# Moving the scan residual from TensorE and ScalarE to VectorE, and reordering the Vector stream around it

A Trainium2 kernel in raw Bass, reviewed for correctness before it was run.

## The reference

~~~python
import numpy as np
import jax
import jax.numpy as jnp
def _softmax(x, axis=-1):
    return jax.nn.softmax(x, axis=axis)
def _gelu(x):
    return jax.nn.gelu(x, approximate=True)
def _silu(x):
    return jax.nn.silu(x)
def _sigmoid(x):
    return jax.nn.sigmoid(x)
def _layernorm(x, axis=-1, eps=1e-05):
    m = jnp.mean(x, axis=axis, keepdims=True)
    v = jnp.var(x, axis=axis, keepdims=True)
    return (x - m) / jnp.sqrt(v + eps)
def _scatter_add(tgt, idx, src, axis=0):
    return tgt.at[idx].add(src)
def _segment_sum(src, seg, n):
    return jax.ops.segment_sum(src, seg, n)
kernel_name = 'mk_vit_tower_d1_tok_img256_r4_248e32'
def setup_inputs(seed: int=0):
    np.random.seed(seed)
    _w = jnp.asarray
    def _rec_inputs():
        import jax
        import jax.numpy as jnp
        _rk = jax.random.key(seed)
        x = -0.000125008 + 0.999885 * jax.random.normal(jax.random.fold_in(_rk, 1), (32, 64, 64, 64), jnp.float32)
        return x
    x = _rec_inputs()
    def _L0_tok_setup():
        import jax, jax.numpy as jnp
        import numpy as np
        B, C, H, W = (32, 64, 64, 64)
        STRIDE, HEADS = (4, 8)
        def _ln(x, w, b):
            mu = x.mean(-1, keepdims=True)
            var = ((x - mu) ** 2).mean(-1, keepdims=True)
            return (x - mu) * jax.lax.rsqrt(var + 1e-05) * w + b
        key = jax.random.key(seed)
        ks = jax.random.split(key, 4)
        return {'features': jax.random.normal(ks[0], (B, C, H, W), dtype=jnp.float32), 'ln_q_w': jnp.ones((C,), jnp.float32), 'ln_q_b': jnp.zeros((C,), jnp.float32), 'Wq': jax.random.normal(ks[1], (C, C), dtype=jnp.float32) * 0.02, 'ln_kv_w': jnp.ones((C,), jnp.float32), 'ln_kv_b': jnp.zeros((C,), jnp.float32), 'Wkv': jax.random.normal(ks[2], (2 * C, C), dtype=jnp.float32) * 0.02, 'proj_w': jax.random.normal(ks[3], (C, C), dtype=jnp.float32) * 0.02, 'proj_b': jnp.zeros((C,), jnp.float32), 'conv_stride': STRIDE, 'num_heads': HEADS}
    _L0_tok_all = _L0_tok_setup()
    _L0_tok_in = {k: v for k, v in _L0_tok_all.items() if k in ('ln_q_w', 'ln_q_b', 'Wq', 'ln_kv_w', 'ln_kv_b', 'Wkv', 'proj_w', 'proj_b')}
    del _L0_tok_all
    def _L0_attn_setup():
        import jax, jax.numpy as jnp
        import numpy as np
        from jax import lax
        def _scan_combine(c1, c2):
            a1, b1 = c1
            a2, b2 = c2
            return (a1 * a2, a2 * b1 + b2)
        key = jax.random.key(seed)
        ks = jax.random.split(key, 6)
        B, L, Cin, N, Cout = (4, 1024, 64, 128, 64)
        s = 0.02
        return {'x': jax.random.normal(ks[0], (B, L, Cin), dtype=jnp.float32), 'Wx': jax.random.normal(ks[1], (Cin, N), dtype=jnp.float32) * s, 'bx': jnp.zeros((N,), dtype=jnp.float32), 'Wbc': jax.random.normal(ks[2], (Cin, 2 * N), dtype=jnp.float32) * s, 'bbc': jnp.zeros((2 * N,), dtype=jnp.float32), 'Wd': jax.random.normal(ks[3], (Cin, N), dtype=jnp.float32) * s, 'bd': jnp.zeros((N,), dtype=jnp.float32), 'Wy': jax.random.normal(ks[4], (N, Cout), dtype=jnp.float32) * s, 'by': jnp.zeros((Cout,), dtype=jnp.float32)}
    _L0_attn_all = _L0_attn_setup()
    _L0_attn_in = {k: v for k, v in _L0_attn_all.items() if k in ('Wx', 'bx', 'Wbc', 'bbc', 'Wd', 'bd', 'Wy', 'by')}
    del _L0_attn_all
    def _L0_ffn_setup():
        import jax, jax.numpy as jnp
        import numpy as np
        INPUT_WIDTH = 64
        DEPTH = 7
        OUTPUT_WIDTH = 64
        N_NODES = 2 ** (DEPTH + 1) - 1
        key = jax.random.key(seed)
        k_x, k_w1, k_w2 = jax.random.split(key, 3)
        init1 = 1.0 / np.sqrt(INPUT_WIDTH)
        x = jax.random.normal(k_x, (2, 256, INPUT_WIDTH), dtype=jnp.float32)
        w1s = jax.random.uniform(k_w1, (N_NODES, INPUT_WIDTH), jnp.float32, -init1, init1)
        b1s = jnp.zeros((N_NODES,), jnp.float32)
        w2s = jax.random.uniform(k_w2, (N_NODES, INPUT_WIDTH, OUTPUT_WIDTH), jnp.float32, -init1, init1)
        b2s = jnp.zeros((N_NODES, OUTPUT_WIDTH), jnp.float32)
        return {'x': x, 'w1s': w1s, 'b1s': b1s, 'w2s': w2s, 'b2s': b2s}
    _L0_ffn_all = _L0_ffn_setup()
    _L0_ffn_in = {k: v for k, v in _L0_ffn_all.items() if k in ('w1s', 'b1s', 'w2s', 'b2s')}
    del _L0_ffn_all
    return {'x': x, 'L0_tok_ln_q_w': _L0_tok_in['ln_q_w'], 'L0_tok_ln_q_b': _L0_tok_in['ln_q_b'], 'L0_tok_Wq': _L0_tok_in['Wq'], 'L0_tok_ln_kv_w': _L0_tok_in['ln_kv_w'], 'L0_tok_ln_kv_b': _L0_tok_in['ln_kv_b'], 'L0_tok_Wkv': _L0_tok_in['Wkv'], 'L0_tok_proj_w': _L0_tok_in['proj_w'], 'L0_tok_proj_b': _L0_tok_in['proj_b'], 'L0_attn_Wx': _L0_attn_in['Wx'], 'L0_attn_bx': _L0_attn_in['bx'], 'L0_attn_Wbc': _L0_attn_in['Wbc'], 'L0_attn_bbc': _L0_attn_in['bbc'], 'L0_attn_Wd': _L0_attn_in['Wd'], 'L0_attn_bd': _L0_attn_in['bd'], 'L0_attn_Wy': _L0_attn_in['Wy'], 'L0_attn_by': _L0_attn_in['by'], 'L0_ffn_w1s': _L0_ffn_in['w1s'], 'L0_ffn_b1s': _L0_ffn_in['b1s'], 'L0_ffn_w2s': _L0_ffn_in['w2s'], 'L0_ffn_b2s': _L0_ffn_in['b2s']}
def reference(x, L0_tok_ln_q_w, L0_tok_ln_q_b, L0_tok_Wq, L0_tok_ln_kv_w, L0_tok_ln_kv_b, L0_tok_Wkv, L0_tok_proj_w, L0_tok_proj_b, L0_attn_Wx, L0_attn_bx, L0_attn_Wbc, L0_attn_bbc, L0_attn_Wd, L0_attn_bd, L0_attn_Wy, L0_attn_by, L0_ffn_w1s, L0_ffn_b1s, L0_ffn_w2s, L0_ffn_b2s):
    import jax
    import jax.numpy as jnp
    def _L0_tok_ref(features, ln_q_w, ln_q_b, Wq, ln_kv_w, ln_kv_b, Wkv, proj_w, proj_b, conv_stride, num_heads):
        import jax, jax.numpy as jnp
        import numpy as np
        B, C, H, W = (32, 64, 64, 64)
        STRIDE, HEADS = (4, 8)
        def _ln(x, w, b):
            mu = x.mean(-1, keepdims=True)
            var = ((x - mu) ** 2).mean(-1, keepdims=True)
            return (x - mu) * jax.lax.rsqrt(var + 1e-05) * w + b
        s = conv_stride
        b, c, hh, ww = features.shape
        h, w = (hh // s, ww // s)
        hw, n, d = (h * w, s * s, c // num_heads)
        scale = c ** (-0.5)
        x = features.reshape(b, c, h, s, w, s)
        reduce_feats = x.mean((3, 5)).reshape(b, c, hw).transpose(0, 2, 1)
        unf = x.transpose(0, 1, 2, 4, 3, 5).reshape(b, c, hw, n).transpose(0, 2, 3, 1)
        q = _ln(reduce_feats, ln_q_w, ln_q_b) @ Wq.T
        q = q.reshape(b, hw, num_heads, d).transpose(0, 2, 1, 3)
        kv = _ln(unf, ln_kv_w, ln_kv_b) @ Wkv.T
        kv = kv.reshape(b, hw, n, 2, num_heads, d).transpose(3, 0, 4, 1, 2, 5)
        k, v = (kv[0], kv[1])
        attn = jax.nn.softmax(jnp.einsum('bhpd,bhpnd->bhpn', q * scale, k), axis=-1)
        aggre = jnp.einsum('bhpn,bhpnd->bhpd', attn, v)
        aggre = aggre.transpose(0, 2, 1, 3).reshape(b, hw, c)
        return reduce_feats + aggre @ proj_w.T + proj_b
    def _L0_attn_ref(x, Wx, bx, Wbc, bbc, Wd, bd, Wy, by):
        import jax, jax.numpy as jnp
        import numpy as np
        from jax import lax
        def _scan_combine(c1, c2):
            a1, b1 = c1
            a2, b2 = c2
            return (a1 * a2, a2 * b1 + b2)
        x_proj = x @ Wx + bx
        BC = x @ Wbc + bbc
        delta = x @ Wd + bd
        Bm, C = jnp.split(BC, 2, axis=-1)
        A_bar = jnp.exp(-jax.nn.softplus(delta))
        B_bar = (1.0 - A_bar) * Bm
        u = B_bar * x_proj
        _, h = lax.associative_scan(_scan_combine, (A_bar, u), axis=1)
        y = C * h
        return y @ Wy + by
    def _L0_ffn_ref(x, w1s, b1s, w2s, b2s):
        import jax, jax.numpy as jnp
        import numpy as np
        INPUT_WIDTH = 64
        DEPTH = 7
        OUTPUT_WIDTH = 64
        N_NODES = 2 ** (DEPTH + 1) - 1
        B, S, D = x.shape
        flat_x = x.reshape(B * S, D)
        T = flat_x.shape[0]
        current = jnp.zeros((T,), dtype=jnp.int32)
        all_nodes = []
        all_logits = []
        for _ in range(DEPTH + 1):
            all_nodes.append(current)
            score = jnp.einsum('td,td->t', flat_x, w1s[current]) + b1s[current]
            all_logits.append(score)
            choice = ((jnp.sign(score) + 1.0) / 2.0).astype(jnp.int32)
            current = current * 2 + choice + 1
        logits = jnp.stack(all_logits, axis=1)
        path_weights = jax.nn.gelu(jnp.abs(logits), approximate=False)
        out = jnp.zeros((T, OUTPUT_WIDTH), dtype=x.dtype)
        for i in range(DEPTH + 1):
            nodes_i = all_nodes[i]
            t_i = jnp.einsum('td,tdo->to', flat_x, w2s[nodes_i]) + b2s[nodes_i]
            out = out + t_i * path_weights[:, i][:, None]
        return out.reshape(B, S, OUTPUT_WIDTH)
    h = _L0_tok_ref(x, L0_tok_ln_q_w, L0_tok_ln_q_b, L0_tok_Wq, L0_tok_ln_kv_w, L0_tok_ln_kv_b, L0_tok_Wkv, L0_tok_proj_w, L0_tok_proj_b, 4, 8)
    h = h + _L0_attn_ref(_layernorm(h, axis=-1), L0_attn_Wx, L0_attn_bx, L0_attn_Wbc, L0_attn_bbc, L0_attn_Wd, L0_attn_bd, L0_attn_Wy, L0_attn_by)
    h = h + _L0_ffn_ref(_layernorm(h, axis=-1), L0_ffn_w1s, L0_ffn_b1s, L0_ffn_w2s, L0_ffn_b2s)
    return h
_drawn_inputs = setup_inputs
def setup_inputs(seed=0):
    import zlib
    import numpy as np
    out = dict(_drawn_inputs(seed))
    spreads = {'L0_tok_ln_q_w': (1.0, 0.6),
     'L0_tok_ln_q_b': (0.0, 2.0),
     'L0_tok_ln_kv_w': (1.0, 0.2),
     'L0_tok_ln_kv_b': (0.0, 0.1),
     'L0_tok_proj_b': (0.0, 0.1),
     'L0_attn_bx': (0.0, 0.1),
     'L0_attn_bbc': (0.0, 0.1),
     'L0_attn_bd': (0.0, 0.8),
     'L0_attn_by': (0.0, 0.1),
     'L0_ffn_b1s': (0.0, 0.1),
     'L0_ffn_b2s': (0.0, 0.1)}
    factors = {'L0_attn_Wd': 3.392, 'L0_tok_Wq': 2.701}
    for name, (base, spread) in spreads.items():
        noise = np.random.default_rng([zlib.crc32(name.encode()), seed]).standard_normal(out[name].shape)
        drawn = base * np.exp(spread * noise) if base else spread * noise
        out[name] = jnp.asarray(drawn.astype(out[name].dtype))
    for name, factor in factors.items():
        out[name] = (out[name] * factor).astype(out[name].dtype)
    return out
~~~

## The kernel before

This version passed the check below.

Parts that the change does not touch are left out, as marked.

~~~python
import numpy as np
import concourse.bass as bass
from concourse import mybir
from contextlib import ExitStack
F32 = mybir.dt.float32
F32R = mybir.dt.float32r
ALU = mybir.AluOpType
ACT = mybir.ActivationFunctionType
AX = mybir.AxisListType
P = 128
B, C, HW = 32, 64, 64
S = 4
TH = HW // S
TOK = TH * TH
NP = S * S
HEADS = 8
HD = C // HEADS
PIX = HW * HW
TILES = B // 2
CH = 512
NCH = PIX // CH
ORDER = [0, 4, 2, 6, 1, 5, 3, 7]
EPS = 1e-5
NX = 3
N_ST = 128
DELTA_TOP = 80.0
BF16 = mybir.dt.bfloat16
def front(nc, ctx, banks, x):
# ... lines 29 to 49 left out
    f["proj"] = banks.enter_context(nc.psum_tensor("s_proj", [P, 2, CH], F32))
    for n in ("delta", "ln2"):
        f["bank_" + n] = banks.enter_context(nc.psum_tensor("s_" + n, [P, CH], F32))
    for n in ("zeroed loaded negated parts mask centred2 squared2 var2 ln2 rstd2 norm2 proj_bx proj_c proj_d "
              "below_top exp_delta softplus decayed one_minus gated driven scanned gated_y").split():
        f["is_" + n] = ctx.enter_context(nc.semaphore("r_" + n))
    return f
FRONT_LOADS, ZEROED = 16 * 12, 5
def half(b):
    return slice(C * b, C * b + C)
def tokenizer(nc, ctx, A, h1, avg, cen, x, f):
    def sb(name, shape, dt=F32):
        return ctx.enter_context(nc.sbuf_tensor(name, shape, dt))
    def bank(name):
        return ctx.enter_context(nc.psum_tensor(name, [P, CH], F32))
    def sem(name):
        return ctx.enter_context(nc.semaphore(name))
# ... lines 67 to 100 left out
    b_a = ctx.enter_context(nc.psum_tensor("b_a", [P, 2, CH], F32))
# ... lines 102 to 109 left out
    LOADS, CENTRED, SELECTED, MASKS, FOLDED = 16 * 6, 8, 28, 33, 7
    zeroed, loaded, masks, scaled, prod, folded, x_top, top_pooled = (sem(n) for n in
        ("w_zeroed", "w_loaded", "w_masks", "w_scaled", "w_prod", "w_folded", "x_top", "top_pooled"))
    TOP = PIX // 2
# ... lines 114 to 200 left out
    LO, HI = slice(0, C), slice(C, P)
# ... lines 202 to 209 left out
    def _(sp):
# ... lines 211 to 219 left out
        for b in range(2):
            sp.dma_start(f["w_p"][half(b), :, :], w).then_inc(loaded, 16)
        sp.dma_start(f["b_p"][:, 0:4], A["scan_biases"]).then_inc(loaded, 16)
        for b in range(2):
            sp.dma_start(f["b_p"][half(b), 4:5], A["L0_attn_by"].rearrange("(c o) -> c o", o=1)).then_inc(loaded, 16)
        sp.dma_start(f["w_y"][:, :], A["L0_attn_Wy"]).then_inc(loaded, 16)
        sp.wait_ge(f["is_zeroed"], ZEROED)
        slot_free(sp, TILES - 2)
        for b in range(2):
            sp.dma_start(f["w_d"][half(b), b, :], w[:, 3, :]).then_inc(loaded, 16)
        for b in range(2):
            sp.dma_start(f["b1"][C * b:C * b + 3, 0:NODES], A["b1r"].broadcast_to([3, NODES])).then_inc(loaded, 16)
            sp.dma_start(f["w1"][half(b), 0:NODES], A["w1T"]).then_inc(loaded, 16)
    @block.scalar
    def _(act):
# ... lines 235 to 251 left out
        def pool_bias(t):
            if not live(t):
                return
            act.wait_ge(done["pooled"], t + 1)
            a.activation(h1[:, TOK * t:TOK * t + TOK], rs2[:, 0:TOK], ACT.Identity, scale=1.0 / NP, bias=vec[:, 7:8]).then_inc(done["pooled_biased"], 1)
        def q_mean(t):
            if not live(t):
# ... lines 259 to 263 left out
        def q_ln(t):
            if not live(t):
                return
            act.wait_ge(done["q_var"], t + 1)
            a.activation(rq[:, :], rq[:, :], ACT.Ln, bias=eps[:, :]).then_inc(done["q_ln"], 1)
        def q_rstd(t):
            if not live(t):
# ... lines 271 to 273 left out
        def q_final(t):
# ... lines 275 to 281 left out
            a.activation(q4[:, t % 2, :, :].rearrange("p h (w s) -> p (h w) s", s=S),
                         qs[:, :].rearrange("p (n s) -> p n s", s=1).broadcast_to([P, TOK, S]),
                         ACT.Identity, bias=vec[:, 5:6]).then_inc(done["q_ready"], 1)
        def kv_mean(t):
            if not live(t):
# ... lines 287 to 296 left out
        def kv_ln(t):
            if not live(t):
                return
            act.wait_ge(done["kv_clamped"], t + 1)
            a.activation(rkv[:, :], rkv[:, :], ACT.Ln, bias=eps[:, :]).then_inc(done["kv_ln"], 1)
        def kv_rstd(t):
            if not live(t):
# ... lines 304 to 322 left out
        for i, w in ((0, 0), (1, 2), (2, 2)):
            a.activation(w_sc[:, i, :], w_ld[:, i, :], ACT.Identity, scale=vec[:, w:w + 1]).then_inc(scaled, 1)
        act.wait_ge(x_top, 16)
        act.wait_ge(zeroed, 3)
# ... lines 327 to 354 left out
        act.wait_ge(f["is_var2"], 1)
        a.activation(r2[:, :], b_l2[:, TOK:2 * TOK], ACT.Ln, bias=eps2[:, :]).then_inc(f["is_ln2"], 1)
        act.wait_ge(f["is_ln2"], 1)
        a.activation(r2[:, :], r2[:, :], ACT.Exp, scale=-0.5).then_inc(f["is_rstd2"], 1)
        act.wait_ge(f["is_negated"], 1)
        act.wait_ge(f["is_proj_d"], 1)
        a.activation(mag[:, :], b_d[:, :], ACT.Relu, scale=-1.0, bias=f["top_d"][:, :]).then_inc(f["is_below_top"], 1)
        act.wait_ge(f["is_below_top"], 1)
        a.activation(mag[:, :], mag[:, :], ACT.Exp, scale=-1.0, bias=f["top"][:, :]).then_inc(f["is_exp_delta"], 1)
        act.wait_ge(f["is_exp_delta"], 1)
        a.activation(mag[:, :], mag[:, :], ACT.Ln, bias=1.0).then_inc(f["is_softplus"], 1)
        act.wait_ge(f["is_softplus"], 1)
        a.activation(f["decay"][:, 0, :], mag[:, :], ACT.Exp, scale=-1.0).then_inc(f["is_decayed"], 1)
        act.wait_ge(f["is_centred2"], 2)
        a.activation(sq2[:, :], b_l2[:, 0:TOK], ACT.Square).then_inc(f["is_squared2"], 1)
        act.wait_ge(f["is_decayed"], 1)
        a.activation(f["om"][:, 0, :], f["decay"][:, 0, :], ACT.Identity, scale=-1.0, bias=1.0).then_inc(f["is_one_minus"], 1)
        act.wait_ge(f["is_var2"], 2)
        act.wait_ge(f["is_norm2"], 1)
        a.activation(r2[:, :], b_l2[:, TOK:2 * TOK], ACT.Ln, bias=eps2[:, :]).then_inc(f["is_ln2"], 1)
        act.wait_ge(f["is_ln2"], 2)
        a.activation(r2[:, :], r2[:, :], ACT.Exp, scale=-0.5).then_inc(f["is_rstd2"], 1)
# ... lines 377 to 453 left out
    def _(v):
# ... lines 455 to 570 left out
        def delta_limit():
            v.wait_ge(f["is_loaded"], FRONT_LOADS)
            d.tensor_scalar(f["top_d"][:, :], f["b_p"][:, 3:4], -1.0, DELTA_TOP, ALU.mult, ALU.add).then_inc(f["is_negated"], 1)
        def bias_parts(first):
            b1, rest, part, sel, total, parts = (f[n] for n in "b1 b1_rest b1_part b1_sel b1_sum is_parts".split())
# ... lines 576 to 597 left out
        def scan_first():
            om, decay, drive, states, y, b_p = (f[n] for n in "om decay drive states y b_p".split())
            v.wait_ge(f["is_proj_bx"], 1)
            v.wait_ge(f["is_one_minus"], 1)
            d.scalar_tensor_tensor(two(om[:, 0, :]), b_p2[:, :, 0:TOK], b_p[:, 1:2], two(om[:, 0, :]), ALU.add, ALU.mult).then_inc(f["is_gated"], 1)
            v.wait_ge(f["is_gated"], 1)
            d.scalar_tensor_tensor(two(drive[:, :]), b_p2[:, :, TOK:2 * TOK], b_p[:, 0:1], two(om[:, 0, :]), ALU.add, ALU.mult).then_inc(f["is_driven"], 1)
            v.wait_ge(f["is_driven"], 1)
            v.wait_ge(f["is_decayed"], 1)
# ... lines 607 to 610 left out
            v.wait_ge(f["is_proj_c"], 1)
            d.scalar_tensor_tensor(two(y[:, :]), b_p2[:, :, 0:TOK], b_p[:, 2:3], two(states[:, :]), ALU.add, ALU.mult).then_inc(f["is_gated_y"], 1)
        for t in range(TILES + 4):
            first = t == TILES + 2
# ... lines 615 to 651 left out
    def _(pe):
# ... lines 653 to 742 left out
        def centre_first(i):
            if i > 0:
                pe.wait_ge(f["is_norm2"], i)
            else:
                pe.wait_ge(done["v_copied"], NCH * TILES)
                pe.wait_ge(done["h1_ready"], 3)
            mm(b_l2[:, 0:TOK], cen[:, :], h1[:, TOK * i:TOK * i + TOK], start=True, stop=True).then_inc(f["is_centred2"], 1)
        def variance_first(i):
            pe.wait_ge(f["is_squared2"], i + 1)
# ... lines 752 to 811 left out
NODES = 255
LEVELS = 8
NT = TILES * 4
ROW = 144
UNITS = 12
GRP = 32
BLK = 128
TOKENS = B * TOK
NBLK = (TOKENS + GRP * (BLK - 1)) // BLK
NBLK += -NBLK % 8
X0, P0, H0, ID0 = 0, 64, 76, 140
KT = 7
REG = TOKENS // BLK + 1
SPARE = GRP * REG
CHN, QC = TILES // 2, 8
EARLY_CHUNKS = CHN - 2
EARLY = 16
LATE = NBLK - EARLY
def scan_and_route(nc, ctx, banks, A, h1, avg, cen, f, wt, gid, row0, ident, rows_d):
    def sb(name, shape, dt=F32):
        return ctx.enter_context(nc.sbuf_tensor("r_" + name, shape, dt))
    def sem(name):
        return ctx.enter_context(nc.semaphore("r_" + name))
# ... lines 835 to 856 left out
    def bank(name, n=1):
        return banks.enter_context(nc.psum_tensor("s_" + name, [P, n, CH], F32))
# ... lines 859 to 863 left out
    below_top, exp_delta, softplus, decayed, one_minus, gated, driven, scanned, gated_y = (f["is_" + n] for n in
        "below_top exp_delta softplus decayed one_minus gated driven scanned gated_y".split())
    centred3, squared3, var3, ln3, rstd3, norm3 = (sem(n + "3") for n in "centred squared var ln rstd norm".split())
    y_out, h2_ready = sem("y_out"), sem("h2_ready")
    h_rows, h_kept, x_rows, x_kept, logits, logits_kept = (sem(n) for n in "h_rows h_kept x_rows x_kept logits logits_kept".split())
    chosen, magnitudes, grouped, hot_ready, ranked, ranks_used, rank_hot, slotted, slots_ready, weights, steps, tables_ready = (sem(n) for n in
        "chosen magnitudes grouped hot_ready ranked ranks_used rank_hot slotted slots_ready weights steps tables_ready".split())
    table_part, table_sum = sem("table_part"), sem("table_sum")
    COUNTED, FLOORED, LEADS, ENDED = (1, 5), (2, 6), 7, (4, 10)
    COLUMN, SUMMED, ROWS_READY = (1, 4), (2, 5), (3, 6)
    scattered = [sem(f"scattered{q}") for q in range(2)]
    block = ctx.enter_context(nc.Block(no_gpsimd_drain=True))
    CONST_LN, CONST_ROUTE, CONST_ALL, CONST_TABLE = 2, 9, 13, 21
    COUNT, ENDS, LEAD = (slice(448 + i, 449 + i) for i in range(3))
# ... lines 878 to 881 left out
    def _(sp):
        n = 0
        def ld(dst, src):
            nonlocal n
            sp.dma_start(dst, src).then_inc(table, 16)
            n += 16
        sp.wait_ge(consts, CONST_ALL)
        spare = rows_d[SPARE * BLK:SPARE * BLK + BLK, :]
        sp.dma_start(spare, fill[:, :]).then_inc(filled, 16)
        w2 = A["w2T"]
        for l in range(6):
            k, side = l // 2, l % 2
            n0, cn = 2 ** l - 1, 2 ** l
            if l == 5:
                ld(wt[half(side), :, k, :], w2[:, n0:n0 + cn, :])
                continue
            r = GRP // cn
            for v in range(cn):
                ld(wt[half(side), v * r:(v + 1) * r, k, :], w2[:, n0 + v:n0 + v + 1, :].broadcast_to([C, r, C]))
        for side in range(2):
            ld(wt[half(side), :, 3, :], w2[:, 63:127, :].rearrange("d (g u) o -> d g u o", u=2)[:, :, side, :])
            for m in range(2):
                ld(wt[half(side), :, 4 + m, :], w2[:, 127:255, :].rearrange("d (g u) o -> d g u o", u=4)[:, :, 2 * m + side, :])
        b2 = A["L0_ffn_b2s"]
        for l in range(6):
# ... lines 907 to 923 left out
    def _(pool):
        g = nc.gpsimd
        n = [0]
        def step(ins):
            ins.then_inc(consts, 1)
            n[0] += 1
            pool.wait_ge(consts, n[0])
        step(g.memset(ident[:, :], 0.0))
        step(g.affine_select(out=ident[:, :], in_=ident[:, :], compare_op=ALU.not_equal, fill=1.0, base=0, pattern=[[-1, P]], channel_multiplier=1))
        step(g.memset(hot[:, QC, :], 0.0))
        step(g.iota(group_no[:, :], pattern=[[1, GRP]], base=0, channel_multiplier=0, allow_small_or_imprecise_dtypes=True))
# ... lines 935 to 980 left out
        def scatter(c, k):
# ... lines 982 to 987 left out
            if c < EARLY_CHUNKS - 1:
# ... lines 989 to 994 left out
                if k == 4:
                    pool.wait_ge(h2_ready, 2 * (c + 2) + 2)
                if k == 5:
                    pool.wait_ge(logits_kept, 4 * (c + 2) + 1)
# ... lines 999 to 1009 left out
    def _(act):
# ... lines 1011 to 1019 left out
        def log_var2(c, k):
# ... lines 1021 to 1024 left out
            if i > 0:
                act.wait_ge(norm2, i)
            a.activation(r2[:, :], b_l2[:, TOK:2 * TOK], ACT.Ln, bias=eps[:, :]).then_inc(ln2, 1)
        def recip_std2(c, k):
            if not live(c):
# ... lines 1030 to 1032 left out
        def delta_kept(c, k):
# ... lines 1034 to 1037 left out
            if i > 0:
                act.wait_ge(decayed, i)
            a.activation(mag[:, :], b_d[:, :], ACT.Relu, scale=-1.0, bias=top_d[:, :]).then_inc(below_top, 1)
        def delta_exp(c, k):
            if not live(c):
                return
            act.wait_ge(below_top, 2 * c + k + 1)
            a.activation(mag[:, :], mag[:, :], ACT.Exp, scale=-1.0, bias=top[:, :]).then_inc(exp_delta, 1)
        def soft_plus(c, k):
            if not live(c):
                return
            act.wait_ge(exp_delta, 2 * c + k + 1)
            a.activation(mag[:, :], mag[:, :], ACT.Ln, bias=1.0).then_inc(softplus, 1)
        def decay_exp(c, k):
            if not live(c):
                return
            i = 2 * c + k
            act.wait_ge(softplus, i + 1)
            if i > 1:
                act.wait_ge(scanned, 2 * (i - 1))
            a.activation(decay[:, i % 2, :], mag[:, :], ACT.Exp, scale=-1.0).then_inc(decayed, 1)
        def complement(c, k):
            if not live(c):
                return
            i = 2 * c + k
            act.wait_ge(decayed, i + 1)
            if i > 1:
                act.wait_ge(driven, i - 1)
            a.activation(om[:, i % 2, :], decay[:, i % 2, :], ACT.Identity, scale=-1.0, bias=1.0).then_inc(one_minus, 1)
        def residual(c, k):
            if not live(c):
                return
            i = 2 * c + k
            act.wait_ge(y_out, i + 1)
            if i > 1:
                act.wait_ge(h_rows, i - 1)
                act.wait_ge(centred3, i - 1)
            a.activation(h2[:, i % 2, :], b_p2[:, 0, TOK:2 * TOK], ACT.Identity, bias=b_p[:, 4:5]).then_inc(h2_ready, 1)
        def square3(c, k):
            if not live(c):
                return
            i = 2 * c + k
            act.wait_ge(centred3, i + 1)
            if i > 0:
                act.wait_ge(var3, i)
            a.activation(sq3[:, :], b_l3[:, 0:TOK], ACT.Square).then_inc(squared3, 1)
        def log_var3(c, k):
            if not live(c):
                return
            i = 2 * c + k
            act.wait_ge(var3, i + 1)
            if i > 0:
                act.wait_ge(norm3, i)
            a.activation(r3[:, :], b_l3[:, TOK:2 * TOK], ACT.Ln, bias=eps[:, :]).then_inc(ln3, 1)
        def recip_std3(c, k):
            if not live(c):
                return
            act.wait_ge(ln3, 2 * c + k + 1)
            a.activation(r3[:, :], r3[:, :], ACT.Exp, scale=-0.5).then_inc(rstd3, 1)
        def turned_rows(c, k, at):
            return pay[:, c % 2, 4 * k:4 * k + 4, at:at + C].rearrange("p (b f) c -> p f b c", b=2)
        def keep_h(c, k):
            if not live(c):
                return
            act.wait_ge(h_rows, 2 * c + k + 1)
            if c > 1:
                act.wait_ge(scattered[c % 2], 16 * QC * (c // 2))
# ... lines 1105 to 1118 left out
            n = 4 * k + 2 * b
            a.activation(lg[:, c % 2, n:n + 2, :], b_g[:, b, :].rearrange("p (f n) -> p f n", f=2), ACT.Copy).then_inc(logits_kept, 1)
        def path_mags(c):
            if not live(c):
                return
            q = c % 2
            act.wait_ge(chosen, 14 * c + 14)
            if c > 1:
                act.wait_ge(scattered[c % 2], 16 * QC * (c // 2))
                act.wait_ge(weights, 9 * (c - 1))
            a.activation(pay[:, q, :, P0:P0 + 6], lg[:, q, :, 0:6], ACT.Abs).then_inc(magnitudes, 1)
            a.activation(pw[:, q, :, :], lg[:, q, :, 6:8], ACT.Abs).then_inc(magnitudes, 1)
        for t in range(2, CHN + 3):
            recip_std3(t - 3, 1)
            delta_kept(t - 2, 1)
            log_var2(t - 1, 0)
            delta_exp(t - 2, 1)
            recip_std2(t - 1, 0)
            soft_plus(t - 2, 1)
            keep_logits(t - 3, 1, 1)
            keep_logits(t - 3, 1, 0)
            residual(t - 2, 0)
            decay_exp(t - 2, 1)
            complement(t - 2, 1)
            keep_h(t - 3, 0)
            delta_kept(t - 1, 0)
            square3(t - 2, 0)
            keep_x(t - 3, 0)
            square2(t - 1, 1)
            log_var3(t - 2, 0)
            keep_h(t - 3, 1)
            recip_std3(t - 2, 0)
            delta_exp(t - 1, 0)
            soft_plus(t - 1, 0)
            log_var2(t - 1, 1)
            decay_exp(t - 1, 0)
            residual(t - 2, 1)
            recip_std2(t - 1, 1)
            complement(t - 1, 0)
            keep_x(t - 3, 1)
            keep_logits(t - 2, 0, 0)
            square3(t - 2, 1)
            keep_logits(t - 2, 0, 1)
            if t - 3 < CHN - 1:
                path_mags(t - 3)
            square2(t, 0)
            log_var3(t - 2, 1)
        late["path_mags"] = lambda: path_mags(CHN - 1)
    @block.vector
    def _(v):
        d = nc.vector
        two = lambda a: a.rearrange("p (b t) -> p b t", b=2)
        def normalise2(c, k):
            if not live(c):
                return
            i = 2 * c + k
            v.wait_ge(rstd2, i + 1)
            if i > 1:
# ... lines 1177 to 1179 left out
        def gate(c, k):
# ... lines 1181 to 1184 left out
            v.wait_ge(one_minus, i + 1)
            d.scalar_tensor_tensor(two(om[:, i % 2, :]), b_p2[:, :, 0:TOK], b_p[:, 1:2], two(om[:, i % 2, :]), ALU.add, ALU.mult).then_inc(gated, 1)
        def drive_in(c, k):
            if not live(c):
                return
            i = 2 * c + k
            v.wait_ge(gated, i + 1)
            d.scalar_tensor_tensor(two(drive[:, :]), b_p2[:, :, TOK:2 * TOK], b_p[:, 0:1], two(om[:, i % 2, :]), ALU.add, ALU.mult).then_inc(driven, 1)
        def scan(c, k):
            if not live(c):
                return
            i = 2 * c + k
            v.wait_ge(driven, i + 1)
            v.wait_ge(decayed, i + 1)
            for b in range(2):
                s = slice(TOK * b, TOK * b + TOK)
                d.tensor_tensor_scan(states[:, s], decay[:, i % 2, s], drive[:, s], 0.0, ALU.mult, ALU.add).then_inc(scanned, 1)
        def gate_y(c, k):
            if not live(c):
                return
            i = 2 * c + k
            v.wait_ge(scanned, 2 * i + 2)
            v.wait_ge(proj_c, i + 1)
            if i > 0:
                v.wait_ge(y_out, i)
            d.scalar_tensor_tensor(two(y[:, :]), b_p2[:, :, 0:TOK], b_p[:, 2:3], two(states[:, :]), ALU.add, ALU.mult).then_inc(gated_y, 1)
        def normalise3(c, k):
            if not live(c):
                return
            i = 2 * c + k
            v.wait_ge(rstd3, i + 1)
            if i > 1:
                v.wait_ge(x_rows, i - 1)
                v.wait_ge(logits, i - 1)
            d.tensor_tensor(xn3[:, i % 2, :], b_l3[:, 0:TOK], r3[:, :], ALU.mult).then_inc(norm3, 1)
        def level(c, l):
            q, s = c % 2, 2 ** (LEVELS - 1 - l) - 1
            if l < 5:
                d.tensor_scalar(bits[:, q, l, :], lg[:, q, :, l], 0.0, float(2 ** (4 - l)), ALU.is_gt, ALU.mult).then_inc(chosen, 1)
            else:
                d.tensor_scalar(bits[:, q, l, :], lg[:, q, :, l], 0.0, None, ALU.is_gt).then_inc(chosen, 1)
            v.wait_ge(chosen, 14 * c + 2 * l + 1)
            d.copy_predicated(lg[:, q, :, l + 1:l + 1 + s], bits[:, q, l, :].rearrange("p (n o) -> p n o", o=1).broadcast_to([P, QC, s]).bitcast(U32),
                              lg[:, q, :, l + 1 + s:l + 1 + 2 * s]).then_inc(chosen, 1)
            v.wait_ge(chosen, 14 * c + 2 * l + 2)
        def choose_top(c):
            if not live(c):
                return
            v.wait_ge(logits_kept, 4 * c + 4)
            if c > 1:
                v.wait_ge(weights, 9 * (c - 1))
            level(c, 0)
        def choose_rest(c):
            if not live(c):
                return
            for l in range(1, LEVELS - 1):
                level(c, l)
        def one_hot(c):
            if not live(c):
                return
            q = c % 2
            d.tensor_reduce(grp[:, :], bits[:, q, 0:5, :].rearrange("p l n -> p n l"), AX.X, ALU.add).then_inc(grouped, 1)
            v.wait_ge(grouped, c + 1)
            if c == 0:
                v.wait_ge(consts, CONST_ROUTE)
            else:
                v.wait_ge(ranked, c)
            d.tensor_tensor(hot[:, 0:QC, :], grp[:, :].rearrange("p (n o) -> p n o", o=1).broadcast_to([P, QC, GRP]),
                            group_no[:, :].rearrange("p (o g) -> p o g", o=1).broadcast_to([P, QC, GRP]), ALU.is_equal).then_inc(hot_ready, 1)
        def slots(c):
            if not live(c):
                return
            q = c % 2
            v.wait_ge(ranked, c + 1)
            d.tensor_tensor(rank[:, :, :], b_t[:, 0:QC * GRP].rearrange("p (n g) -> p n g", g=GRP),
                            base[:, q, :].rearrange("p (o g) -> p o g", o=1).broadcast_to([P, QC, GRP]), ALU.add).then_inc(ranks_used, 1)
            d.tensor_tensor(base[:, 1 - q, :], b_t[:, QC * GRP:(QC + 1) * GRP], base[:, q, :], ALU.add).then_inc(ranks_used, 1)
            v.wait_ge(ranks_used, 2 * c + 2)
            d.tensor_tensor(rank[:, :, :], rank[:, :, :], hot[:, 0:QC, :], ALU.mult).then_inc(rank_hot, 1)
# ... lines 1264 to 1297 left out
            step(d.tensor_scalar(count_i[:, :], rest[:, :], float(BLK - 1), None, ALU.add))
            step(d.tensor_scalar(count_i[:, :], count_i[:, :], BLK.bit_length() - 1, None, ALU.logical_shift_right))
            d.tensor_copy(blocks[:, :], count_i[:, :]).then_inc(table_part, 1)
            v.wait_ge(table_part, FLOORED[1])
            step(d.scalar_tensor_tensor(lead[:, :], blocks[:, :], -float(BLK), b_t[0:GRP, COUNT], ALU.mult, ALU.add))
            d.tensor_scalar(lead[:, :], lead[:, :], float(BLK - 1), None, ALU.add).then_inc(table_part, 1)
        def ends_late():
            v.wait_ge(table_sum, ROWS_READY[0])
            d.tensor_scalar(free_blocks[:, :], blocks[:, :], -1.0, float(REG), ALU.mult, ALU.add).then_inc(table_part, 1)
            v.wait_ge(table_sum, SUMMED[1])
            step(d.tensor_copy(block_end[:, :], b_t[0:GRP, ENDS]))
            d.tensor_scalar(ended[:, :], block_no[:, :], block_end[:, :], None, ALU.is_ge).then_inc(table_part, 1)
            d.tensor_copy(lead_step[:, :], b_t[0:GRP, LEAD]).then_inc(table_part, 1)
        def table_late():
            v.wait_ge(table_sum, ROWS_READY[1])
            d.tensor_scalar(gid[0:1, EARLY:NBLK], b_t[0:1, 0:LATE], float(GRP - 1), None, ALU.min).then_inc(tables_ready, 1)
            step(d.tensor_copy(lead_row[:, :], b_t[0:1, 2 * LATE:3 * LATE]))
            step(d.tensor_tensor(at_block[:, :], b_t[0:1, LATE:2 * LATE], block_no[0:1, :], ALU.add))
            step(d.tensor_scalar(at_block[:, :], at_block[:, :], float(SPARE), None, ALU.min))
            d.scalar_tensor_tensor(row0[0:1, EARLY:NBLK], at_block[:, :], float(BLK), lead_row[:, :], ALU.mult, ALU.add).then_inc(tables_ready, 1)
        normalise2(1, 0)
        gate(0, 1)
        for t in range(2, CHN + 3):
            early = t == EARLY_CHUNKS + 3
            drive_in(t - 2, 1)
            scan(t - 2, 1)
            gate_y(t - 2, 1)
            normalise3(t - 2, 0)
            if early:
                floor_early()
            choose_rest(t - 3)
            normalise2(t - 1, 1)
            gate(t - 1, 0)
            one_hot(t - 3)
            if early:
                ends_early()
            drive_in(t - 1, 0)
            scan(t - 1, 0)
            normalise3(t - 2, 1)
            gate_y(t - 1, 0)
            if t - 3 < CHN - 1:
                slots(t - 3)
            if t - 3 == EARLY_CHUNKS - 1:
                count_rows()
            if early:
                table_early()
            normalise2(t, 0)
            choose_top(t - 2)
            gate(t - 1, 1)
        late["slots"] = lambda: slots(CHN - 1)
        late["count_rows"], late["floor"], late["ends"], late["table"] = count_rows, floor_late, ends_late, table_late
    @block.tensor
    def _(pe):
        mm = nc.tensor.matmul
        def centre2(c, k):
            if not live(c):
                return
            i = 2 * c + k
            if i > 0:
                pe.wait_ge(norm2, i)
            mm(b_l2[:, 0:TOK], cen[:, :], h1[:, TOK * i:TOK * i + TOK], start=True, stop=True).then_inc(centred2, 1)
        def spread2(c, k):
            if not live(c):
                return
            pe.wait_ge(squared2, 2 * c + k + 1)
            mm(b_l2[:, TOK:2 * TOK], avg[:, :], sq2[:, :], start=True, stop=True).then_inc(var2, 1)
        def project_bx(c, k):
            if not live(c):
                return
            i = 2 * c + k
            pe.wait_ge(norm2, i + 1)
            if i > 0:
                pe.wait_ge(h2_ready, i)
            for at, kind in ((0, 1), (TOK, 0)):
                for b in range(2):
                    j = mm(b_p2[:, b, at:at + TOK], w_p[half(b), kind, :], xn2[half(b), i % 2, :], start=True, stop=True)
            j.then_inc(proj_bx, 1)
        def project_c(c, k):
            if not live(c):
                return
            i = 2 * c + k
            pe.wait_ge(driven, i + 1)
            for b in range(2):
                j = mm(b_p2[:, b, 0:TOK], w_p[half(b), 2, :], xn2[half(b), i % 2, :], start=True, stop=True)
            j.then_inc(proj_c, 1)
        def project_d(c, k):
            if not live(c):
                return
            i = 2 * c + k
            pe.wait_ge(norm2, i + 1)
            if i > 0:
                pe.wait_ge(below_top, i)
            for b in range(2):
                j = mm(b_d[:, TOK * b:TOK * b + TOK], w_d[:, b, :], xn2[:, i % 2, :], start=True, stop=True)
            j.then_inc(proj_d, 1)
        def project_y(c, k):
            if not live(c):
                return
            pe.wait_ge(gated_y, 2 * c + k + 1)
            if 2 * c + k == 0:
                pe.wait_ge(consts, CONST_LN)
            i = 2 * c + k
            for b in range(2):
                mm(b_p2[half(b), 0, TOK:2 * TOK], w_y[:, :], y[:, TOK * b:TOK * b + TOK], start=True, stop=False)
            mm(b_p2[:, 0, TOK:2 * TOK], ident[:, :], h1[:, TOK * i:TOK * i + TOK], start=False, stop=True).then_inc(y_out, 1)
        def turn_h(c, k):
            if not live(c):
                return
            i = 2 * c + k
            pe.wait_ge(h2_ready, i + 1)
            if i == 0:
                pe.wait_ge(consts, CONST_LN)
            if k == 1:
                pe.wait_ge(x_kept, i)
            else:
                pe.wait_ge(ranks_used, 2 * c)
            for f in range(2):
                j = nc.tensor.transpose(b_t[:, P * f:P * f + P], h2[:, i % 2, P * f:P * f + P], ident[:, :])
            j.then_inc(h_rows, 1)
        def turn_x(c, k):
            if not live(c):
                return
            i = 2 * c + k
            pe.wait_ge(norm3, i + 1)
            pe.wait_ge(h_kept, i + 1)
            for f in range(2):
                j = nc.tensor.transpose(b_t[:, P * f:P * f + P], xn3[:, i % 2, P * f:P * f + P], ident[:, :])
            j.then_inc(x_rows, 1)
        def centre3(c, k):
            if not live(c):
                return
            i = 2 * c + k
            pe.wait_ge(h2_ready, i + 1)
            if i > 0:
                pe.wait_ge(norm3, i)
            mm(b_l3[:, 0:TOK], cen[:, :], h2[:, i % 2, :], start=True, stop=True).then_inc(centred3, 1)
        def spread3(c, k):
            if not live(c):
# ... lines 1436 to 1438 left out
        def score(c, k):
# ... lines 1440 to 1445 left out
            else:
                pe.wait_ge(parts, 10)
                pe.wait_ge(consts, CONST_ROUTE)
            for f in range(2):
                for b in range(2):
                    mm(b_g[:, b, 256 * f:256 * f + 256], xn3[half(b), i % 2, P * f:P * f + P], w1[half(b), :], start=True, stop=False)
                for b in range(2):
                    j = mm(b_g[:, b, 256 * f:256 * f + 256], one[half(b), :], b1_sum[half(b), :], start=False, stop=True)
            j.then_inc(logits, 1)
        def ranks(c):
# ... lines 1456 to 1460 left out
            n = (QC + 1) * GRP
            mm(b_t[:, 0:n], tri[:, :], flat, start=True, stop=False)
            for s in range(1, QC + 1):
                j = mm(b_t[:, GRP * s:n], one[:, :], flat[:, 0:n - GRP * s], start=False, stop=s == QC)
            j.then_inc(ranked, 1)
        def turn_count(last, bank):
            pe.wait_ge(table_part, COUNTED[last])
            if not last:
                pe.wait_ge(consts, CONST_TABLE)
                pe.wait_ge(below_top, 2 * CHN)
            else:
# ... lines 1472 to 1484 left out
        def rows_late():
            pe.wait_ge(table_part, ENDED[1])
            mm(b_t[0:1, 0:LATE], ones[:, 0:1], ended[:, :], start=True, stop=True)
            mm(b_t[0:1, LATE:2 * LATE], free_blocks[:, :], ended[:, :], start=True, stop=True)
            mm(b_t[0:1, 2 * LATE:3 * LATE], lead_step[:, :], ended[:, :], start=True, stop=False)
            mm(b_t[0:1, 2 * LATE:3 * LATE], lead[0:1, 0:1], ones[0:1, :], start=False, stop=True).then_inc(table_sum, 1)
        spread2(1, 0)
        project_y(0, 0)
# ... lines 1493 to 1526 left out
        late["turn_count"], late["sum"], late["rows"] = lambda: turn_count(1, b_t), sum_late, rows_late
    scan_done = {"b_p2": (h2_ready, 2 * CHN), "b_d": (tables_ready, 2), "b_l2": (norm2, 2 * CHN), "b_g": (logits_kept, 4 * CHN), "b_l3": (norm3, 2 * CHN)}
    return block, (tables_ready, scattered, table, table_loads[0], late, scan_done, (b_p2, b_d, b_l2, b_g, b_l3))
def mix_blocks(nc, ctx, block, routed, wt, gid, row0, ident, rows_d, out_d):
    def sb(name, shape, dt=F32):
        return ctx.enter_context(nc.sbuf_tensor(name, shape, dt))
    def sem(name):
        return ctx.enter_context(nc.semaphore(name))
    ROWS, RING = 16, 4
    PAIRS, TURN = NBLK // 2, ROWS // 2
    TURNS, PEELED = NBLK // ROWS, 2
# ... lines 1538 to 1542 left out
    orow = sb("orow", [P, ROWS, C])
    tables_ready, scattered, table, table_loads, late, scan_done, (b_p2, b_d, b_l2, b_g, b_l3) = routed
    turned = [[b_p2[:, 0, :], b_p2[:, 1, :]], [b_d, b_l2]]
    ob = [b_g[:, i, :] for i in range(2)]
    rb = b_l3
# ... lines 1548 to 1658 left out
    def _(pe):
        mm = nc.tensor.matmul
        def step(k, j):
# ... lines 1662 to 1669 left out
            for h in range(2):
                if there(m):
# ... lines 1672 to 1682 left out
                    pe.wait_ge(weighed, m + 1)
                    nc.tensor.transpose(turned[h][1][:, 2 * P:3 * P], rows[:, i, 16:ROW], ident[:, :]).then_inc(turned_b, 1)
            if there(m - 1):
                i = (2 * j - 2) % RING
# ... lines 1687 to 1695 left out
            if there(m - 2):
                pe.wait_ge(mixed_kept, m - 1)
                if due(m - 2):
                    pe.wait_ge(back_kept, m - 2)
                nc.tensor.transpose(rb[:, 0:P], oT[:, j % 2, :], ident[:, :]).then_inc(back, 1)
        for signal, n in scan_done.values():
            pe.wait_ge(signal, n)
        steps_of(pe, step, 2)
    @block.gpsimd
    def _(pool):
        for b in range(NBLK):
# ... lines 1707 to 1714 left out
            nc.gpsimd.indirect_dma_start(out_d, bass.IndirectOffsetOnAxis(ap=rows[:, i, ID0:ID0 + 1].bitcast(I32), axis=0), orow[:, i, :], None,
                                         bounds_check=TOKENS - 1, oob_is_err=False).then_inc(written[i], 16)
        for i in range(ROWS):
            pool.wait_ge(written[i], 16 * TURNS)
def program(nc, A, out):
    rows_d = nc.dram_tensor("rows_by_group", ((SPARE + 1) * BLK, ROW), F32, kind="Internal").ap()
    with ExitStack() as top:
        h1, avg, cen = (top.enter_context(nc.sbuf_tensor(n, [P, w], F32)) for n, w in (("h1", TILES * TOK), ("avg", P), ("cen", P)))
        x = top.enter_context(nc.sbuf_tensor("x_px", [P, NX, PIX], F32))
# ... lines 1724 to 1727 left out
        wt = top.enter_context(nc.sbuf_tensor("wt", [P, GRP, KT, C], F32))
        gid, row0 = (top.enter_context(nc.sbuf_tensor(n, [1, P], I32)) for n in ("gid", "row0"))
        ident = top.enter_context(nc.sbuf_tensor("ident", [P, P], F32))
        with ExitStack() as ctx:
            block, routed = scan_and_route(nc, ctx, banks, A, h1, avg, cen, f, wt, gid, row0, ident, rows_d)
            mix_blocks(nc, ctx, block, routed, wt, gid, row0, ident, rows_d, out)
            banks.close()
def preorder(node=0, level=0):
    if level == LEVELS - 1:
        return [node]
    return [node] + preorder(2 * node + 1, level + 1) + preorder(2 * node + 2, level + 1)
_INS = ["x", "L0_attn_Wy", "L0_attn_by", "L0_ffn_b2s"]
def kernel(**inputs):
# ... lines 1741 to 1752 left out
    A = {n: nc.dram_tensor("in_" + n, a.shape, mybir.dt.from_np(a.dtype), kind="ExternalInput").ap() for n, a in arrays.items()}
    out = nc.dram_tensor("out", (TOKENS, C), F32, kind="ExternalOutput").ap()
# ... lines 1755 to 1758 left out
~~~

## The change

The residual `h2 = y @ Wy + by + h1` used to be built by an identity matmul of `h1` on TensorE, followed by a biased copy out of PSUM on ScalarE. One VectorE `scalar_tensor_tensor` now adds the bias and `h1` to the projected output. This saves one fp32 matmul per tile and takes an activation off the busy ScalarE stream. The second tree level is split into `choose_second`, so that Vector has work to do while `project_y` runs.

~~~diff
--- before.py
+++ after.py
@@ -1063,17 +1063,8 @@
             act.wait_ge(decayed, i + 1)
             if i > 1:
                 act.wait_ge(driven, i - 1)
             a.activation(om[:, i % 2, :], decay[:, i % 2, :], ACT.Identity, scale=-1.0, bias=1.0).then_inc(one_minus, 1)
-        def residual(c, k):
-            if not live(c):
-                return
-            i = 2 * c + k
-            act.wait_ge(y_out, i + 1)
-            if i > 1:
-                act.wait_ge(h_rows, i - 1)
-                act.wait_ge(centred3, i - 1)
-            a.activation(h2[:, i % 2, :], b_p2[:, 0, TOK:2 * TOK], ACT.Identity, bias=b_p[:, 4:5]).then_inc(h2_ready, 1)
         def square3(c, k):
             if not live(c):
                 return
             i = 2 * c + k
@@ -1136,9 +1127,8 @@
             recip_std2(t - 1, 0)
             soft_plus(t - 2, 1)
             keep_logits(t - 3, 1, 1)
             keep_logits(t - 3, 1, 0)
-            residual(t - 2, 0)
             decay_exp(t - 2, 1)
             complement(t - 2, 1)
             keep_h(t - 3, 0)
             delta_kept(t - 1, 0)
@@ -1151,9 +1141,8 @@
             delta_exp(t - 1, 0)
             soft_plus(t - 1, 0)
             log_var2(t - 1, 1)
             decay_exp(t - 1, 0)
-            residual(t - 2, 1)
             recip_std2(t - 1, 1)
             complement(t - 1, 0)
             keep_x(t - 3, 1)
             keep_logits(t - 2, 0, 0)
@@ -1207,8 +1196,17 @@
             v.wait_ge(proj_c, i + 1)
             if i > 0:
                 v.wait_ge(y_out, i)
             d.scalar_tensor_tensor(two(y[:, :]), b_p2[:, :, 0:TOK], b_p[:, 2:3], two(states[:, :]), ALU.add, ALU.mult).then_inc(gated_y, 1)
+        def residual(c, k):
+            if not live(c):
+                return
+            i = 2 * c + k
+            v.wait_ge(y_out, i + 1)
+            if i > 1:
+                v.wait_ge(h_rows, i - 1)
+                v.wait_ge(centred3, i - 1)
+            d.scalar_tensor_tensor(h2[:, i % 2, :], b_p2[:, 0, TOK:2 * TOK], b_p[:, 4:5], h1[:, TOK * i:TOK * i + TOK], ALU.add, ALU.add).then_inc(h2_ready, 1)
         def normalise3(c, k):
             if not live(c):
                 return
             i = 2 * c + k
@@ -1236,10 +1234,14 @@
             level(c, 0)
         def choose_rest(c):
             if not live(c):
                 return
-            for l in range(1, LEVELS - 1):
+            for l in range(2, LEVELS - 1):
                 level(c, l)
+        def choose_second(c):
+            if not live(c):
+                return
+            level(c, 1)
         def one_hot(c):
             if not live(c):
                 return
             q = c % 2
@@ -1315,8 +1317,9 @@
             step(d.tensor_tensor(at_block[:, :], b_t[0:1, LATE:2 * LATE], block_no[0:1, :], ALU.add))
             step(d.tensor_scalar(at_block[:, :], at_block[:, :], float(SPARE), None, ALU.min))
             d.scalar_tensor_tensor(row0[0:1, EARLY:NBLK], at_block[:, :], float(BLK), lead_row[:, :], ALU.mult, ALU.add).then_inc(tables_ready, 1)
         normalise2(1, 0)
+        residual(0, 0)
         gate(0, 1)
         for t in range(2, CHN + 3):
             early = t == EARLY_CHUNKS + 3
             drive_in(t - 2, 1)
@@ -1324,8 +1327,10 @@
             gate_y(t - 2, 1)
             normalise3(t - 2, 0)
             if early:
                 floor_early()
+            choose_second(t - 3)
+            residual(t - 2, 1)
             choose_rest(t - 3)
             normalise2(t - 1, 1)
             gate(t - 1, 0)
             one_hot(t - 3)
@@ -1341,8 +1346,9 @@
                 count_rows()
             if early:
                 table_early()
             normalise2(t, 0)
+            residual(t - 1, 0)
             choose_top(t - 2)
             gate(t - 1, 1)
         late["slots"] = lambda: slots(CHN - 1)
         late["count_rows"], late["floor"], late["ends"], late["table"] = count_rows, floor_late, ends_late, table_late
@@ -1393,14 +1399,11 @@
         def project_y(c, k):
             if not live(c):
                 return
             pe.wait_ge(gated_y, 2 * c + k + 1)
-            if 2 * c + k == 0:
-                pe.wait_ge(consts, CONST_LN)
-            i = 2 * c + k
             for b in range(2):
-                mm(b_p2[half(b), 0, TOK:2 * TOK], w_y[:, :], y[:, TOK * b:TOK * b + TOK], start=True, stop=False)
-            mm(b_p2[:, 0, TOK:2 * TOK], ident[:, :], h1[:, TOK * i:TOK * i + TOK], start=False, stop=True).then_inc(y_out, 1)
+                j = mm(b_p2[half(b), 0, TOK:2 * TOK], w_y[:, :], y[:, TOK * b:TOK * b + TOK], start=True, stop=True)
+            j.then_inc(y_out, 1)
         def turn_h(c, k):
             if not live(c):
                 return
             i = 2 * c + k
~~~

## The check

The check is the build for the chip, then a run in the instruction-level simulator with its race detector on. The run must end, and the outputs must be finite and agree with the reference within bounds. The ways it can end:

A. it passes
B. a data race: two accesses to the same memory (SBUF, PSUM or DRAM) that nothing orders, a PSUM bank conflict among them
C. a semaphore race: a wait that different increments can meet, or an increment or clear that is not ordered with a wait and can change what the wait sees
D. deadlock or hang: instructions wait on each other for ever, whether the build finds the cycle, the simulator stops, or the run times out
E. NaN or inf turns up in an output or on the way
F. wrong values: finite, but they differ from the reference by more than the check allows
G. a read of memory that was never written or still holds another tile's data, or an access out of bounds
H. the build refuses the kernel: no space, an operand or instruction that the hardware rules do not allow, or a check of the builder such as low-precision accumulation
I. the chip stops the program with an error

## The review, before the run

**Counts.** `residual` runs once before the loop for (0,0). It then runs as `residual(t - 2, 1)` and `residual(t - 1, 0)` for t = 2..10. With CHN = 8 that covers i = 0..15 once each, in order, so `h2_ready` reaches 16. This matches `scan_done`'s `(h2_ready, 2 * CHN)`. Only VectorE now increments it. `y_out` still rises by one per tile. Levels 0, then 1, then 2..6 keep `chosen` at 14 per chunk in the same order.

**PSUM `b_p2`.** `project_y(i)` follows `gated_y`, so `drive_in` and `gate_y` of tile i have finished reading. `residual(i)` waits `y_out, i + 1`. The next writer, `project_bx(i+1)`, waits `h2_ready, i+1`. ScalarE no longer reads this bank in the scan, so PE and Vector alternate. Both half matmuls now start and stop their own groups on disjoint quadrants. The `start` flag clears bits, not data (the Trainium skill, "PSUM — Partial Sum Buffer"). The increment sits on the last matmul, as in `project_bx`.

**`h2`.** There are two slots. Tile i-2's readers are `turn_h` and `centre3`, and `h_rows` and `centred3` are both waited to i-1. Safe.

**Other operands.** `h1` was complete for PE's reads in this block, which carry no wait of their own, and nothing in the visible code writes it here. `b_p[:, 4:5]` is among the 12 front loads that Vector awaited in `delta_limit`. `y` is still guarded by `y_out >= i` in `gate_y`.

**Removed `consts` wait.** `project_y` no longer reads `ident`. `turn_h(0,0)` has its own `CONST_LN` wait.

**ScalarE's lost waits.** `square3`, `log_var3`, `keep_h`, `decay_exp` and `complement` each carry the wait they need (`centred3`, `norm3`, `h_rows`, `scanned`, `driven`). None leaned on `residual`.

**Deadlock, `residual(t-1,0)`.**
- It needs `h_rows >= 2t-3`, which is `turn_h(t-2,0)`. That needs `ranks_used >= 2(t-2)`, supplied by `slots(t-3)`, which stands earlier in the same Vector trip.
- `normalise2(t,0)` before it needs `recip_std2(t,0)`. In the old ScalarE order that already preceded this residual.
- `gate(t-1,1)` after it already depended on it through `project_bx`.

**Deadlock, `residual(t-2,1)`.**
- `normalise3(t-2,0)` before it needs `recip_std3(t-2,0)`. That preceded the residual on ScalarE and comes after `keep_h(t-3,1)`, so `h_rows` is already met.
- `normalise2(t-1,1)` after it needs `recip_std2(t-1,1)`, which used to follow the residual on ScalarE.
- `choose_rest` feeds only later work.

**Pool pacing.** `scatter(c, 4)` waits for `residual(c+2,1)` in Vector trip c+4. The `keep_h` that needs that scatter is in ScalarE trip c+5. No cycle.

**Least trusted place.** At t = 9, `floor_early()` stands before `residual(7,1)` and waits on PE's early `turn_count`. `centre3(7,1)` waits for that residual. If the omitted PE loop issues `turn_count` after `centre3(7,1)`, Vector and PE block each other. Besides the `consts` count from Pool's setup, `turn_count` needs only `count_rows` from t = 8 and `below_top` 16, both available near the start of trip 9. `floor_early`'s position suggests it is issued early, but the PE order is not shown.

**Operands.** There is one PSUM input and one SBUF input. All are [128, 256], all start at partition 0, with a [P,1] scalar. This is the same form as `gate_y`, so it is legal.

**Numerics.** (y + by) + h1 in fp32 is the same sum. A last-bit change could flip a tree decision only for a score almost at zero.

A 0.80, B 0.04, C 0.01, D 0.09, E 0.01, F 0.03, G 0.01, H 0.01, I 0.00

Forecast: A

## The result

The version passed the check. It also gave the right result on a Trainium2 chip.

## An earlier try

An earlier version of this change deadlocked:

~~~text
DeadlockException: Deadlock detected!
simulate(): machine quiescent with 50 timeline(s) still parked — deadlock:
  core 0 I-4698: parked on SemWait { wait: SyncWait { sync_type: semaphore, id: 194, ant_name: Some("r_magnitudes"), wait_mode: sem_ge_imm, wait_value: Some(2), wait_reg: None }, receive_overhead_ns: 35 }
  core 0 I-4699: parked on DeviceAcquire { device: Engine { engine: Pool, component: WAIT_STAGE }, role: OTHER, parts: DeviceParts { mask: 65535, mode: 0 } }
  core 0 I-4700: parked on DeviceAcquire { device: Engine { engine: Pool, component: WAIT_STAGE }, role: OTHER, parts: DeviceParts { mask: 65535, mode: 0 } }
  core 0 I-4702: parked on DeviceAcquire { device: Engine { engine: Pool, component: WAIT_STAGE }, role: OTHER, parts: DeviceParts { mask: 65535, mode: 0 } }
  core 0 I-4703: parked on DeviceAcquire { device: Engine { engine: Pool, component: WAIT_STAGE }, role: OTHER, parts: DeviceParts { mask: 65535, mode: 0 } }
  core 0 I-4704: parked on DeviceAcquire { device: Engine { engine: Pool, component: WAIT_STAGE }, role: OTHER, parts: DeviceParts { mask: 65535, mode: 0 } }
[cut]
~~~

From that version to this one:

~~~diff
--- before.py
+++ after.py
@@ -1312,18 +1312,19 @@
             d.tensor_copy(lead_step[:, :], b_t[0:GRP, LEAD]).then_inc(table_part, 1)
         def table_late():
             v.wait_ge(table_sum, ROWS_READY[1])
             d.tensor_scalar(gid[0:1, EARLY:NBLK], b_t[0:1, 0:LATE], float(GRP - 1), None, ALU.min).then_inc(tables_ready, 1)
             step(d.tensor_copy(lead_row[:, :], b_t[0:1, 2 * LATE:3 * LATE]))
             step(d.tensor_tensor(at_block[:, :], b_t[0:1, LATE:2 * LATE], block_no[0:1, :], ALU.add))
             step(d.tensor_scalar(at_block[:, :], at_block[:, :], float(SPARE), None, ALU.min))
             d.scalar_tensor_tensor(row0[0:1, EARLY:NBLK], at_block[:, :], float(BLK), lead_row[:, :], ALU.mult, ALU.add).then_inc(tables_ready, 1)
         normalise2(1, 0)
+        residual(0, 0)
         gate(0, 1)
         for t in range(2, CHN + 3):
             early = t == EARLY_CHUNKS + 3
             drive_in(t - 2, 1)
             scan(t - 2, 1)
             gate_y(t - 2, 1)
             normalise3(t - 2, 0)
             if early:
                 floor_early()
~~~

## Which parts matter

Each of these was run through the same check:

- the change without its part at lines 1067 to 1075 (from `def residual(c, k):`) of the kernel before: passed the check
- the change without its part at lines 1345 to 1402 (from `choose_top(t - 2)`) of the kernel before: deadlocked ("DeadlockException: Deadlock detected! / simulate(): machine quiescent with 30 timeline(s) still parked — deadlock: /   core 0 I-4698: parked on SemWait { wait: SyncWait { sync_type: semaphore, id: 194, ant_name: Some("r_magnitudes"), wait_mode: sem_ge_imm, wait_value: Some(2), wait_reg: None }, receive_overhead_ns: 35 }")

## Why

The move puts `residual` on the same in-order stream as `gate`, so its place in Vector's code order now matters.

**The chain.** `project_bx` for tile i has `if i > 0: pe.wait_ge(h2_ready, i)`. The next `gate` uses what it writes, and `residual` for tile i-1 gives that count. So `residual(i-1)` must stand before `gate(i)` on Vector. The new order does this for every tile:
- `residual(0, 0)` stands before `gate(0, 1)` in front of the loop.
- `residual(t - 2, 1)` stands before `gate(t - 1, 0)`.
- `residual(t - 1, 0)` stands before `gate(t - 1, 1)`.

Each `residual(i)` also follows its own `gate_y(i)`, so its `v.wait_ge(y_out, i + 1)` can be met. In the kernel before, ScalarE issued `residual` and could run it while Vector stood in `gate`.

**The slip that broke it.** The earlier try lacked only the line `residual(0, 0)` before the loop.
- In that version's Vector order, `gate(0, 1)` comes first. The first `residual`, for (0,1), comes later, in trip t = 2.
- On PE, `project_bx(0, 1)` waits for `h2_ready` 1, which nothing before that `residual` gives.
- Vector therefore waits on PE, and PE waits on a Vector instruction behind the waiter. `residual(0, 1)` also needs `y_out` 2, whose data passes through that same projection.

The run deadlocked, and adding the one line cured it. The log shows Pool parked on `r_magnitudes` with value 2. `path_mags(0)` gives that count, and it needs `chosen` 14 from Vector's trip t = 3. The Pool wait is thus a consequence, not the cycle.

**The run without lines 1345 to 1402.** It drops `residual(t - 1, 0)`, and it also restores the old `project_y`. After (0,0) and (0,1) the count stands at 2. In Vector order `gate(1, 1)` ends trip t = 2, and `residual(1, 1)` comes in trip t = 3. PE's `project_bx(1, 1)` wants 3. Read from the code, this is the same kind of cycle one chunk later, and the same Pool wait is shown. The old `project_y` with the new residual would add `h1` twice. That alone is not run, and here the deadlock hides it.

**The run without lines 1067 to 1075.** It only leaves an uncalled ScalarE definition in place, so its pass says nothing about the design.

**Memory and values.**
- `residual` reads `b_p2[:, 0, TOK:2 * TOK]` after `y_out`. The next writer, `project_bx`, waits on `h2_ready`.
- The two `h2` slots are guarded by `v.wait_ge(h_rows, i - 1)` and `v.wait_ge(centred3, i - 1)`. No run drops either. By the code the second looks implied already: `normalise3` for tile i-2 stands earlier on Vector and waits for `rstd3`, whose chain passes through `square3`'s wait on `centred3`.
- `(y + by) + h1` replaces the identity matmul, and `stop` now falls on each half's only matmul.
- `project_y` may drop its `consts` wait because it no longer reads `ident`, and `turn_h` keeps its own.

**Not settled.** `gate`'s wait on `proj_bx` is on a left-out line, and the logs are cut before any Vector or PE entry. The exact instructions parked there are therefore read from code. Whether `choose_second` is needed at all is not run. The PE order around `floor_early` is not shown; the pass says only that it does not block.

## On a chip

This version also gave the right result on a Trainium2 chip, but one chip run shows one timing. The Trainium skill, "PSUM — Partial Sum Buffer", says two engines in one bank and quadrant raise a collision error and can corrupt data, so around `residual`'s read of `b_p2` the chip relies on `y_out` and `h2_ready` to keep TensorE and VectorE apart; that rests on the code.

## The review in hindsight

The forecast was right. The deciding step was the count: `residual` "runs once before the loop for (0,0)" and then covers i = 0..15 in order. The earlier try shows that this one call separates a pass from a deadlock. The review also named the link that makes order matter: "`gate(t-1,1)` after it already depended on it through `project_bx`".

There is one real gap. The deadlock section works through the two calls inside the loop but never asks whether `residual(0, 0)` stands before `gate(0, 1)` in front of it, and that is the pair the earlier try got wrong. The least-trusted place was given to `floor_early()`, where no run shown found trouble. Reading the three lines before the loop against `pe.wait_ge(h2_ready, i)` would have closed the prologue too.

## What to carry to other kernels

When an operation moves to another engine's in-order stream, list every instruction of that stream that depends on its semaphore, also through another engine, and check that the moved operation stands before each of them. Do this for the lines in front of the loop as well as for one general trip: where a call's tile index shifts by a trip, as `residual(t - 2, 0)` became `residual(t - 1, 0)` here, the first tile drops out of the loop and must be issued in front of it. In a deadlock log, the first parked wait may be far downstream; follow its count back to the engine whose code order closes the cycle.
